# A change to a kernel

A Trainium2 kernel in raw Bass. Each change is traced through the code before it is run; then its result is given, and at the end why.

## The inputs

From the reference program:

~~~python
kernel_name = 'mk_seq_preln_d1_jaxref_r4_785af5'
~~~

The reference program's inputs, by name, type and shape:

~~~text
L0_attn_x: float32 [32, 512, 256]
L0_attn_Wq: float32 [256, 256]
L0_attn_Wk: float32 [256, 256]
L0_attn_Wv: float32 [256, 256]
L0_attn_Wu: float32 [256, 256]
L0_attn_bu: float32 [256]
L0_ffn_W_r: float32 [256, 256]
L0_ffn_W_k: float32 [256, 256]
L0_ffn_W_v: float32 [256, 256]
L0_ffn_mu_r: float32 [256]
L0_ffn_mu_k: float32 [256]
~~~

## The kernel

This version passes the check below. Parts that the changes do not touch are left out, as marked.

~~~python
from contextlib import ExitStack
import concourse.bass as bass
from concourse import mybir
ALU = mybir.AluOpType
ACT = mybir.ActivationFunctionType
AX = mybir.AxisListType
F32 = mybir.dt.float32
F32R = mybir.dt.float32r
BF16 = mybir.dt.bfloat16
P = 128
B, T, C = 32, 512, 256
H, D = 16, 16
HALF = D // 2
CB = C // P
TC = T // P
GH = 4
NG = H // GH
# ... lines 18 to 23 left out
VW = D + 1
# ... lines 25 to 30 left out
class Seq:
    def __init__(self, add, i=None):
        self.add, self.i = add, i
    def plus(self, d):
        return Seq(self.add + d, self.i)
    def active(self):
        return self.i is not None or 0 <= self.add < B
    def index(self, eng):
        return self.add if self.i is None else eng.snap(self.i * 2 + self.add)
    def has(self, per, n):
        return self.i is not None or per * self.add + n > 0
    def count(self, per, n):
        if self.i is None:
            return min(max(per * self.add + n, 0), per * B)
        return self.i * (2 * per) + (per * self.add + n)
def layer_kernel(nc, x, wq, wk, wv, wu, bu, w_r, w_k, w_v, mu_r, mu_k, cos_t, sin_t, out):
    scratch = nc.dram_tensor("parts_scratch", [2, 2, 3 * D, H * T], BF16)
    with ExitStack() as ctx:
        def sb(name, shape, dt=F32):
            return ctx.enter_context(nc.sbuf_tensor(name, shape, dt))
        def sem(name):
# ... lines 52 to 60 stand in the diff
        mhalf = sb("mhalf", [P, 2])
        mu_sb = sb("mu_sb", [P, 2, CB])
        q_st = [sb(f"q_st{n}", [P, H, T], BF16) for n in range(2)]
        k_st = [sb(f"k_st{n}", [P, H, T], BF16) for n in range(2)]
        v_ext = [sb(f"v_ext{n}", [P, TC, H * VW + 32 - VW]) for n in range(2)]
        probs = sb("probs", [P, SLOTS, GH, T])
        xn = sb("xn", [P, TC, C])
        xnT_hi = sb("xnT_hi", [P, CB, T], F32R)
        xnT_lo = sb("xnT_lo", [P, CB, T], F32R)
        stats1 = sb("stats1", [P, TC, 6])
        mv1 = sb("mv1", [P, TC, 2])
        rs1 = sb("rs1", [P, TC])
        nm1 = sb("nm1", [P, TC])
        ve1 = sb("ve1", [P, TC])
        mean1 = sb("mean1", [P, TC])
        rope_t = sb("rope_t", [P, 2, T])
        rot = sb("rot", [P, 2, 2, T])
        parts = sb("parts", [P, 2, 3, 2, T], BF16)
# ... lines 79 to 91 stand in the diff
        nm2 = sb("nm2", [P, TC])
        ve2 = sb("ve2", [P, TC])
        mean2 = sb("mean2", [P, TC])
        mixT = yn[:, :, :].rearrange("p (o c) d -> p o (c d)", o=CB)
        xrT = sb("xrT", [P, CB, T])
        r_hi = sb("r_hi", [P, CB, T], F32R)
        r_lo = sb("r_lo", [P, CB, T], F32R)
        f_hi = sb("f_hi", [P, CB, T], F32R)
        f_lo = sb("f_lo", [P, CB, T], F32R)
        gate = sb("gate", [P, TC, C])
        st_ps = ctx.enter_context(nc.psum_tensor("st_ps", [P, 2, T], F32))
        s_ps = ctx.enter_context(nc.psum_tensor("s_ps", [P, 2, T], F32))
        pv_ps = ctx.enter_context(nc.psum_tensor("pv_ps", [P, 2, T], F32))
        d_ps = ctx.enter_context(nc.psum_tensor("d_ps", [P, 2, T], F32))
        w_qk_in, w_in, c_in, ident_ok, const_ok = sem("w_qk_in"), sem("w_in"), sem("c_in"), sem("ident_ok"), sem("const_ok")
        wT_ready, w_hi_done, wT_done = sem("wT_ready"), sem("w_hi_done"), sem("wT_done")
        x_in, xres_in, parts_out, stack_in = sem("x_in"), sem("xres_in"), sem("parts_out"), sem("stack_in")
        mrow_in, attn_in, out_stored = sem("mrow_in"), sem("attn_in"), sem("out_stored")
        st_ready, s_ready, pv_done = sem("st_ready"), sem("s_ready"), sem("pv_done")
        xT_ready, qk_ready, v_ready = sem("xT_ready"), sem("qk_ready"), sem("v_ready")
        mt_ready, wu_ready, yT_ready = sem("mt_ready"), sem("wu_ready"), sem("yT_ready")
        k_ready, r_ready, o_ready = sem("k_ready"), sem("r_ready"), sem("o_ready")
        exp_done, xn_done, xnT_done = sem("exp_done"), sem("xn_done"), sem("xnT_done")
        v_done, hi_done, lo_done = sem("v_done"), sem("hi_done"), sem("lo_done")
        yn_done, ynT_done = sem("yn_done"), sem("ynT_done")
# ... lines 117 to 122 stand in the diff
        ln1_scale, ln2_scale = sem("ln1_scale"), sem("ln2_scale")
        norm_step, attn_done = sem("norm_step"), sem("attn_done")
        res_done, gated = sem("res_done"), sem("gated")
        qk_done, rope_step = sem("qk_done"), sem("rope_step")
        sub1, sub2 = sem("sub1"), sem("sub2")
# ... lines 128 to 146 stand in the diff
                n -= 2
                if n < 0:
                    n += len(JOBS)
                    b = b.plus(-1)
                if b.i is None and b.add < FIRST:
                    return None
                _, d, _, done, per, k = JOBS[n]
                if b.plus(d).active():
                    return done, b.plus(d).count(per, k)
        def weight_bank(w):
            return (d_ps, st_ps, s_ps, pv_ps)[w // 2][:, w % 2, :]
        def steps(eng, body, first=FIRST):
            for b in range(first, LOOP_FROM):
                body(Seq(b), b % 2)
            with eng.Fori(0, LOOP_PAIRS) as i:
                for par in range(2):
                    body(Seq(LOOP_FROM + par, i), par)
# ... lines 164 to 170 left out
        block = ctx.enter_context(nc.Block())
        @block.sync
        def _(sp):
            sp.dma_start(xn[:, :, :], x[0].rearrange("(c p) d -> p c d", p=P)).then_inc(x_in, 16)
            for w, src in enumerate((wq, wk, wv, wu, w_r, w_k, w_v)):
                sp.dma_start(probs[:, w // GH, w % GH, :].rearrange("p (o c) -> p o c", o=CB),
                             src.rearrange("(o p) c -> p o c", p=P)).then_inc(w_qk_in if w < 2 else w_in, 16)
            sp.dma_start(cos_sb[:, :], cos_t).then_inc(c_in, 16)
            sp.dma_start(sin_sb[:, :], sin_t).then_inc(c_in, 16)
            sp.dma_start(bu_sb[:, :], bu.rearrange("(a c) -> a c", a=1).to_broadcast([P, C])).then_inc(c_in, 16)
# ... lines 181 to 187 left out
            def step(b, par):
# ... lines 189 to 215 left out
                def move_attn(s, g):
                    if not s.active():
                        return
                    sp.wait_ge(attn_done, s.count(4, g + 1))
                    carry_wait(b)
                    if g == 0:
                        if s.plus(-1).has(2, 2):
                            sp.wait_ge(wu_ready, s.plus(-1).count(2, 2))
                    for j in range(GH):
                        row = (g * GH + j) * D
                        sp.dma_start(attnT[row % P:row % P + D, row // P, :],
                                     attn[32 * j:32 * j + D, :]).then_inc(attn_in, 16)
                def move_max(s, g):
                    if not s.active():
                        return
                    sp.wait_ge(msplit, s.count(16, 4 * g + 4))
                    dst = q_st[(s.add) % 2]
                    for m in range(MROWS):
                        sp.dma_start(dst[SROWS + m:SROWS + m + 1, g * GH:(g + 1) * GH, :]
                                     .rearrange("p h (c t) -> p (h c) t", c=TC),
                                     mparts[:, m, :]).then_inc(mrow_in, 16)
                def load_residual():
                    if b.active():
                        n = b.index(sp)
                        if b.plus(-2).has(2, 2):
                            sp.wait_ge(out_done, b.plus(-2).count(2, 2))
                        carry_wait(b)
                        sp.dma_start(y[par][:, :, :], x[n].rearrange("(c p) d -> p c d", p=P)).then_inc(xres_in, 16)
                def load_x():
                    s = b.plus(3)
                    if s.active():
                        n = s.index(sp)
# ... lines 248 to 250 left out
                def store_parts(s, half, t):
                    if s.active():
                        sp.wait_ge(sub2, s.count(2, t + 1))
                        carry_wait(b)
                        if s.plus(-2).has(96, 96):
                            sp.wait_ge(stack_in, s.plus(-2).count(96, 96))
# ... lines 257 to 265 stand in the diff
                move_max(b, 2)
# ... lines 267 to 274 stand in the diff
        @block.gpsimd
        def _(pool):
            nc.gpsimd.memset(ident[:, :], 0.0).then_inc(ident_ok, 1)
            pool.wait_ge(ident_ok, 1)
            nc.gpsimd.affine_select(out=ident[:, :], in_=ident[:, :], compare_op=ALU.not_equal, fill=1.0, base=0,
# ... lines 280 to 283 left out
            def step(b, par):
                def finish():
                    s = b.plus(-2)
                    if s.active():
                        for n in range(2):
                            pool.wait_ge(gated, s.count(2, n + 1))
                            t = gate[:, 2 * n:2 * n + 2, :]
                            nc.gpsimd.tensor_tensor(t, t, y[par][:, 2 * n:2 * n + 2, :], ALU.add).then_inc(out_done, 1)
                def add_bu():
                    s = b.plus(-1)
                    if s.active():
                        pool.wait_ge(xres_in, s.count(16, 16))
                        nc.gpsimd.tensor_tensor(y[1 - par][:, :, :], y[1 - par][:, :, :],
                                                bu_sb[:, :].rearrange("p (a c) -> p a c", a=1)
                                                .to_broadcast([P, TC, C]), ALU.add).then_inc(bu_added, 1)
                def rope_mults(t, r):
                    s = b.plus(2)
                    if s.active() and not first(s):
                        k = 6 * t + 2 * r
                        pool.wait_ge(qk_done, s.count(4, 2 * t + r + 1))
# ... lines 304 to 317 left out
                def rope_sums(t):
                    s = b.plus(2)
                    if s.active() and not first(s):
# ... lines 321 to 324 left out
                        nc.gpsimd.tensor_tensor(rot[:, t, 0, :], rot[:, t, 0, :], rope_t[:, 1, :],
                                                ALU.subtract).then_inc(rope_step, 1)
                def rest1(t):
                    s = b.plus(2)
                    if s.active() and not first(s):
                        pool.wait_ge(hi_done, s.count(2, t + 1))
                        nc.gpsimd.tensor_tensor(rot[:, t, :, :], rot[:, t, :, :], parts[:, t, 0, :, :],
                                                ALU.subtract).then_inc(sub1, 1)
                def rest2(s, t):
                    if s.active() and not first(s):
                        pool.wait_ge(lo_done, s.count(2, t + 1))
                        nc.gpsimd.tensor_tensor(parts[:, t, 2, :, :], rot[:, t, :, :], parts[:, t, 1, :, :],
                                                ALU.subtract).then_inc(sub2, 1)
                def difference(o):
                    s = b.plus(-1)
                    if s.active():
                        pool.wait_ge(ynT_done, s.count(2, o + 1))
                        if s.plus(-1).has(2, o + 1):
                            pool.wait_ge(r_lo_done, s.plus(-1).count(2, o + 1))
                        nc.gpsimd.tensor_tensor(xrT[:, o, :], ynT[:, o, 1:T + 1], ynT[:, o, 0:T],
                                                ALU.subtract).then_inc(diff_done, 1)
                def low_r(o):
                    s = b.plus(-1)
                    if s.active():
# ... lines 349 to 354 stand in the diff
                        pool.wait_ge(f_hi_done, s.count(4, 2 * k + o + 1))
                        nc.gpsimd.tensor_tensor(f_lo[:, o, :], mixT[:, o, :], f_hi[:, o, :],
                                                ALU.subtract).then_inc(f_lo_done, 1)
                def scales(s, n, stat, scale, ve, mean, rs, nm):
                    if s.active():
                        a, z = 2 * n, 2 * n + 2
                        pool.wait_ge(stat, s.count(6, 3 * n + 3))
                        nc.gpsimd.tensor_tensor(rs[:, a:z], ve[:, a:z], mhalf[:, :], ALU.pow).then_inc(scale, 1)
                        pool.wait_ge(scale, s.count(4, 2 * n + 1))
                        nc.gpsimd.tensor_tensor(nm[:, a:z], mean[:, a:z], rs[:, a:z], ALU.mult).then_inc(scale, 1)
                def square(o):
                    s = b.plus(-1)
                    if s.active():
                        pool.wait_ge(relu_done, s.count(2, o + 1))
# ... lines 369 to 375 stand in the diff
                rope_mults(0, 1)
                rope_sums(0)
                difference(0)
                difference(1)
                low_f(0, 0)
                low_f(0, 1)
                rope_mults(1, 0)
                low_r(0)
# ... lines 384 to 395 stand in the diff
            step(Seq(FIRST), FIRST % 2)
            for n in range(2):
                pool.wait_ge(const_ok, 2 * n + 1)
                nc.gpsimd.memset(v_ext[n][:, :, :], 1.0).then_inc(const_ok, 1)
# ... lines 400 to 402 left out
            nc.gpsimd.memset(ynT[:, :, 0:1], 0.0).then_inc(const_ok, 1)
# ... lines 404 to 406 left out
        @block.scalar
        def _(act):
            def step(b, par):
                def v_evac(n):
                    s = b.plus(1)
                    if s.active():
                        act.wait_ge(v_ready, s.count(2, n + 1))
                        if b.plus(-1).has(UNITS, UNITS):
                            act.wait_ge(pv_done, b.plus(-1).count(UNITS, UNITS))
                        nc.scalar.activation(
                            v_ext[1 - par][:, 2 * n:2 * n + 2, 0:H * VW].rearrange("p c (h d) -> p c h d", h=H)[:, :, :, 0:D],
                            d_ps[:, BANK["V", n], :].rearrange("p (c h d) -> p c h d", c=2, h=H), ACT.Copy).then_inc(v_done, 1)
                def xT_evac(n):
                    s = b.plus(2)
                    if s.active():
                        act.wait_ge(xT_ready, s.count(2, n + 1))
                        if s.plus(-1).has(2, 2):
                            act.wait_ge(v_ready, s.plus(-1).count(2, 2))
                        nc.scalar.activation(xnT_hi[:, n, :], d_ps[:, BANK["XT", n], :], ACT.Copy).then_inc(xnT_done, 1)
                def yT_evac(n):
                    s = b.plus(-1)
                    if s.active():
# ... lines 429 to 437 stand in the diff
                            nc.scalar.activation(xn[:, c, :], xn[:, c, :], ACT.Identity, scale=rs1[:, c:c + 1],
                                                 bias=nm1[:, c:c + 1]).then_inc(xn_done, 1)
                def norm2(n):
                    s = b.plus(-1)
                    if s.active():
                        act.wait_ge(ln2_scale, s.count(4, 2 * n + 2))
                        if s.plus(-1).has(4, 4):
                            act.wait_ge(f_lo_done, s.plus(-1).count(4, 4))
                        for c in (2 * n, 2 * n + 1):
                            nc.scalar.activation(yn[:, c, :], y[1 - par][:, c, :], ACT.Identity, scale=rs2[:, c:c + 1],
                                                 bias=nm2[:, c:c + 1]).then_inc(yn_done, 1)
                def qk_evac(t, r):
                    s = b.plus(2)
                    if s.active():
                        act.wait_ge(qk_ready, s.count(4, 2 * t + r + 1))
                        if s.has(12, 6 * t):
                            act.wait_ge(rope_step, s.count(12, 6 * t))
                        nc.scalar.activation(rope_t[:, r, :], d_ps[:, BANK["QK"[t], r], :],
                                             ACT.Copy).then_inc(qk_done, 1)
                def high(t):
                    s = b.plus(2)
                    if s.active():
                        act.wait_ge(rope_step, s.count(12, 6 * t + 6))
                        if s.plus(-1).has(32, 32):
                            act.wait_ge(parts_out, s.plus(-1).count(32, 32))
                        nc.scalar.activation(parts[:, t, 0, :, :], rot[:, t, :, :], ACT.Copy).then_inc(hi_done, 1)
                def middle(s, t):
                    if s.active():
                        act.wait_ge(sub1, s.count(2, t + 1))
                        nc.scalar.activation(parts[:, t, 1, :, :], rot[:, t, :, :], ACT.Copy).then_inc(lo_done, 1)
                def relu(n):
                    s = b.plus(-1)
                    if s.active():
                        act.wait_ge(k_ready, s.count(2, n + 1))
                        act.wait_ge(f_lo_done, s.count(4, n + 1))
                        nc.scalar.activation(mixT[:, n, :], d_ps[:, BANK["FK", n], :], ACT.Relu).then_inc(relu_done, 1)
                def high_r(o):
                    s = b.plus(-1)
                    if s.active():
                        act.wait_ge(shift_done, s.count(4, 3 + o))
# ... lines 478 to 491 stand in the diff
                    nc.scalar.activation(f_hi[:, o, :], mixT[:, o, :], ACT.Copy).then_inc(f_hi_done, 1)
                def tanh(n):
                    s = b.plus(-1)
                    if s.active():
                        act.wait_ge(r_ready, s.count(2, n + 1))
                        if s.has(16, 0):
# ... lines 498 to 517 stand in the diff
                            n = GH * u + j
                            act.wait_ge(st_ready, b.count(SCORES, n + 1))
                            if j == 0:
                                if b.has(UNITS, u - SLOTS + 1):
                                    act.wait_ge(pv_done, b.count(UNITS, u - SLOTS + 1))
                            nc.scalar.activation(probs[:, u % SLOTS, j, :], st_ps[:, n % 2, :], ACT.Exp,
                                                 scale=float(D) ** -0.5).then_inc(exp_done, 1)
                        for f, *args in extras.get((u, j), []):
                            f(*args)
            steps(act, step)
        @block.vector
        def _(dve):
            def turned_weight(w, name):
                dve.wait_ge(wT_ready, w + 1)
                src = weight_bank(w).rearrange("p (o i c) -> p o i c", o=CB, i=CB)
                scale = 0.5 if name == "fv" else 1.0
                def places(tile):
                    for o in range(CB):
                        for i in range(CB):
                            if name in ("q", "k"):
                                yield (src[:, o, i, :].rearrange("p (h i r) -> p r i h", i=HALF, r=2),
# ... lines 539 to 552 stand in the diff
                                                             in1=high[:, r], op0=ALU.mult, op1=ALU.subtract)
                ins.then_inc(wT_done, 1)
            def step(b, par):
                def row_max(u, qc):
                    s, h = row_max_at(b, u)
# ... lines 558 to 561 left out
                def split_max(s, g, half):
                    if not s.active():
                        return
                    m = d_ps[0:GH * TC, BANK["M", g], 0:P]
                    if half == 0:
                        dve.wait_ge(mt_ready, s.count(4, g + 1))
                        if s.has(48 * NG, 48 * g):
                            dve.wait_ge(mrow_in, s.count(48 * NG, 48 * g))
                        nc.vector.tensor_scalar(mparts[:, 0, :], m, -1.0, None, ALU.mult).then_inc(msplit, 1)
                        dve.wait_ge(msplit, s.count(16, 4 * g + 1))
                        nc.vector.scalar_tensor_tensor(out=mres[:, :], in0=m, scalar=-1.0, in1=mparts[:, 0, :],
                                                       op0=ALU.mult, op1=ALU.subtract).then_inc(msplit, 1)
                    else:
                        dve.wait_ge(msplit, s.count(16, 4 * g + 2))
                        nc.vector.tensor_copy(mparts[:, 1, :], mres[:, :]).then_inc(msplit, 1)
                        dve.wait_ge(msplit, s.count(16, 4 * g + 3))
                        nc.vector.tensor_tensor(mparts[:, 2, :], mres[:, :], mparts[:, 1, :],
                                                ALU.subtract).then_inc(msplit, 1)
# ... lines 580 to 591 stand in the diff
                        dve.wait_ge(norm_step, s.count(3 * NG, 3 * g + 2))
                        nc.vector.tensor_tensor(blocks[:, :, 0:D], blocks[:, :, 0:D],
                                                inv[:, :].rearrange("p (k r) -> p k r", r=1)
                                                .to_broadcast([P, T // 32, D]), ALU.mult).then_inc(norm_step, 1)
                    else:
# ... lines 597 to 603 stand in the diff
                        return
                    if n == 0:
                        dve.wait_ge(bu_added, s.count(1, 1))
                    dve.wait_ge(wu_ready, s.count(2, n + 1))
                    t = y[1 - par][:, 2 * n:2 * n + 2, :].rearrange("p c d -> p (c d)")
                    nc.vector.tensor_tensor(t, d_ps[:, BANK["WU", n], :], t, ALU.add).then_inc(res_done, 1)
                def layer_stats(s, n, stage, done, src, stats, mv, ve, nm, used):
                    a, z = 2 * n, 2 * n + 2
                    chunks, per, k = range(a, z), 6, 3 * n
                    if stage == 0:
                        for c in chunks:
                            ins = nc.vector.bn_stats(stats[:, c, :], src[:, c, :])
                        ins.then_inc(done, 1)
# ... lines 617 to 619 left out
                    for c in chunks:
                        ins = nc.vector.bn_aggr(mv[:, c, :], stats[:, c, :])
                    ins.then_inc(done, 1)
                    dve.wait_ge(done, s.count(per, k + 2))
                    if s.plus(-1).has(4, 4):
# ... lines 625 to 627 left out
                def stats1_of(n, stage):
# ... lines 629 to 633 left out
                def stats2_of(n, stage):
                    s = b.plus(-1)
                    if s.active():
                        if stage == 0:
                            dve.wait_ge(res_done, s.count(2, n + 1))
                        layer_stats(s, n, stage, ln2_stat, y[1 - par], stats2, mv2, ve2, mean2, yn_done)
                def split_xnT(n):
                    s = b.plus(2)
                    if s.active():
                        dve.wait_ge(xnT_done, s.count(2, n + 1))
                        nc.vector.tensor_tensor(xnT_lo[:, n, :], d_ps[:, BANK["XT", n], :], xnT_hi[:, n, :],
                                                ALU.subtract).then_inc(xnT_split, 1)
                def shift(n, o):
# ... lines 647 to 652 left out
                    dst = (xrT, mixT)[n]
                    nc.vector.scalar_tensor_tensor(out=dst[:, o, :], in0=xrT[:, o, :], in1=ynT[:, o, 0:T],
                                                   scalar=mu_sb[:, n, o:o + 1], op0=ALU.mult,
                                                   op1=ALU.add).then_inc(shift_done, 1)
                def gate_v(s, n):
                    if s.active():
                        dve.wait_ge(o_ready, s.count(2, n + 1))
                        dve.wait_ge(tanh_done, s.count(2, n + 1))
                        t = gate[:, 2 * n:2 * n + 2, :].rearrange("p c d -> p (c d)")
                        nc.vector.scalar_tensor_tensor(out=t, in0=t, scalar=1.0, in1=d_ps[:, BANK["O", n], :],
                                                       op0=ALU.add, op1=ALU.mult).then_inc(gated, 1)
                def first_rope(t):
# ... lines 665 to 667 left out
                    dve.wait_ge(qk_done, 2 * t + 1)
# ... lines 669 to 671 left out
                    dve.wait_ge(qk_done, 2 * t + 2)
# ... lines 673 to 677 left out
                    nc.vector.tensor_tensor(rot[:, t, 0, :], rot[:, t, 0, :], rope_t[:, 1, :],
                                            ALU.subtract).then_inc(rope_step, 1)
                def first_rest(t, part):
                    if not first(b.plus(2)):
                        return
                    if part == 0:
                        dve.wait_ge(hi_done, t + 1)
                        nc.vector.tensor_tensor(rot[:, t, :, :], rot[:, t, :, :], parts[:, t, 0, :, :],
                                                ALU.subtract).then_inc(sub1, 1)
                    else:
                        dve.wait_ge(lo_done, t + 1)
# ... lines 689 to 718 stand in the diff
                        for f, *args in extras.get((u, qc), []):
                            f(*args)
            step(Seq(FIRST), FIRST % 2)
            for w in range(4):
                turned_weight(w, WEIGHTS[w])
            dve.wait_ge(c_in, 16 * CONSTS)
            step(Seq(FIRST + 1), (FIRST + 1) % 2)
            for w in range(4, 7):
                turned_weight(w, WEIGHTS[w])
            steps(dve, step, FIRST + 2)
        @block.tensor
        def _(pe):
            pe.wait_ge(ident_ok, 2)
            pe.wait_ge(w_qk_in, 16 * 2)
            for w in range(7):
                if w == 2:
                    pe.wait_ge(w_in, 16 * 5)
                src = probs[:, w // GH, w % GH, :].rearrange("p (o c) -> p o c", o=CB)
                for o in range(CB):
                    for i in range(CB):
                        ins = nc.tensor.transpose(weight_bank(w)[:, (o * CB + i) * P:(o * CB + i + 1) * P],
                                                  src[:, o, i * P:(i + 1) * P], ident[:, :])
                ins.then_inc(wT_ready, 1)
            pe.wait_ge(wT_done, 2)
            def step(b, par):
                def score_T(u, j):
# ... lines 745 to 748 left out
                    if c == 0 and j == 0:
                        pe.wait_ge(mrow_in, b.count(48 * NG, 48 * (g + 1)))
                    if b.has(SCORES, n - 1):
                        pe.wait_ge(exp_done, b.count(SCORES, n - 1))
                    nc.tensor.matmul(st_ps[:, n % 2, :], k_st[par][0:SROWS + MROWS, h, c * P:(c + 1) * P],
                                     q_st[par][0:SROWS + MROWS, h, :], start=True, stop=True).then_inc(st_ready, 1)
                def score(u, qc):
# ... lines 756 to 758 left out
                    n, half = h * TC + qc, s.add % 2
                    if n == 0:
                        pe.wait_ge(stack_in, s.count(96, 96))
                        if first(s):
                            pe.wait_ge(wT_done, 7)
                    if s.has(SCORES, n - 1):
                        pe.wait_ge(max_done, s.count(SCORES, n - 1))
                    nc.tensor.matmul(s_ps[:, n % 2, :], q_st[half][0:SROWS, h, qc * P:(qc + 1) * P],
                                     k_st[half][0:SROWS, h, :], start=True, stop=True).then_inc(s_ready, 1)
                def values(s, half, u):
# ... lines 769 to 772 left out
                    if u == 0:
                        pe.wait_ge(v_done, s.count(2, 2))
                    if c == 0 and s.has(3 * NG, 3 * g - 5):
                        pe.wait_ge(norm_step, s.count(3 * NG, 3 * g - 5))
                    for j in range(GH):
                        h = GH * g + j
                        ins = nc.tensor.matmul(pv_ps[32 * j:32 * j + 32, g % 2, :], v_ext[half][:, c, VW * h:VW * h + 32],
                                               probs[:, u % SLOTS, j, :], start=(c == 0), stop=(c == TC - 1))
                    ins.then_inc(pv_done, 1)
# ... lines 782 to 793 left out
                def turn(s, name, n, src, src_done, done):
# ... lines 795 to 798 left out
                    for c in range(TC):
                        ins = nc.tensor.transpose(bank[:, c * P:(c + 1) * P], src[:, c, n * P:(n + 1) * P], ident[:, :])
                    ins.then_inc(done, 1)
                def products(bank, w, x, first, last):
                    for k, (a, z) in enumerate(((0, 0), (0, 1), (1, 0))):
                        ins = nc.tensor.matmul(bank, w[a], x[z], start=first and k == 0, stop=last and k == 2)
                    return ins
                def channel_rows(s, name, n, i, w, src, src_done, per, k, done):
# ... lines 807 to 811 left out
                    ins = products(bank, [t[:, i, n * P:(n + 1) * P] for t in w], [t[:, i, :] for t in src],
                                   i == 0, i == CB - 1)
                    if i == CB - 1:
                        ins.then_inc(done, 1)
                def token_rows(s, name, n, m, w, src, src_done, per, k, done):
                    if not s.active():
                        return
                    bank = open_bank(name, n) if m == 0 else d_ps[:, BANK[name, n], :]
                    if m == 0:
                        pe.wait_ge(src_done, s.count(per, k))
# ... lines 822 to 833 stand in the diff
                    return w_hi[name], w_lo[name]
                def dense(u, half):
                    name = DENSE[u]
                    prev = b.plus(-1)
                    if name == "XT":
                        turn(b.plus(2), "XT", half, xn, xn_done, xT_ready)
                    elif name == "YT":
                        turn(prev, "YT", half, yn, yn_done, yT_ready)
                    elif name[:-1] in ("Q", "K"):
                        channel_rows(b.plus(2), name[0], int(name[1]), half,
                                     weight(name[0].lower()), (xnT_hi, xnT_lo), xnT_split, 2, 2, qk_ready)
                    elif name[:-1] == "FK":
                        channel_rows(prev, "FK", int(name[-1]), half, weight("fk"), (f_hi, f_lo), f_lo_done, 4, 2, k_ready)
                    elif name[:-1] == "V":
# ... lines 848 to 858 stand in the diff
                        score(u, j)
                        if j in (1, 2):
                            dense(u, j - 1)
                    if u == 0:
                        values(b.plus(-1), 1 - par, UNITS - 1)
                    else:
                        values(b, par, u - 1)
# ... lines 866 to 870 left out
            pe.wait_ge(wT_done, 4)
# ... lines 872 to 875 left out
def kernel(**inputs):
# ... lines 877 to 879 left out
    half = C // 2
    theta = (np.float32(1.0) / np.float32(10000.0) ** (np.arange(half, dtype=np.float32) / np.float32(half))).astype(np.float32)
    angle = np.arange(T, dtype=np.float32)[None, :] * theta[:, None]
# ... lines 883 to 894 left out
~~~

## The check

Each version is built for the chip and then run in the instruction-level simulator with its race detector on. The run must end, and the outputs must be finite and agree with the reference within bounds. A version can fail by a data race, a semaphore race, a deadlock, NaN or inf, wrong values, a read of memory that it has not written, or a refusal by the build. The simulator fills memory that was never written with NaN and refuses most reads of bytes that still belong to an earlier tile.

## Change 1, to the kernel above

~~~diff
--- before.py
+++ after.py
@@ -52,9 +52,8 @@
             return ctx.enter_context(nc.semaphore(name))
         ident = sb("ident", [P, P])
         WEIGHTS = ("q", "k", "v", "u", "r", "fk", "fv")
-        wuT = sb("wuT", [P, CB, C])
-        w_hi = {n: sb("w_hi_" + n, [P, CB, C], F32R) for n in WEIGHTS if n != "u"}
-        w_lo = {n: sb("w_lo_" + n, [P, CB, C], F32R) for n in WEIGHTS if n != "u"}
+        w_hi = {n: sb("w_hi_" + n, [P, CB, C], F32R) for n in WEIGHTS}
+        w_lo = {n: sb("w_lo_" + n, [P, CB, C], F32R) for n in WEIGHTS}
         cos_sb = sb("cos_sb", [P, T])
         sin_sb = sb("sin_sb", [P, T])
         bu_sb = sb("bu_sb", [P, C])
@@ -79,13 +78,13 @@
         mx = sb("mx", [P, H * TC])
         mres = sb("mres", [GH * TC, P])
         mparts = sb("mparts", [GH * TC, MROWS, P], BF16)
-        sums = sb("sums", [P, T])
         inv = sb("inv", [P, T // 32])
         attn = sb("attn", [P, T])
         attnT = sb("attnT", [P, CB, T])
         y = [sb(f"y{n}", [P, TC, C]) for n in range(2)]
         yn = sb("yn", [P, TC, C])
         ynT = sb("ynT", [P, CB, T + 1])
+        sums = ynT[:, 0, 1:T + 1]
         stats2 = sb("stats2", [P, TC, 6])
         mv2 = sb("mv2", [P, TC, 2])
         rs2 = sb("rs2", [P, TC])
@@ -117,6 +116,7 @@
         xnT_split = sem("xnT_split")
         r_hi_done, r_lo_done = sem("r_hi_done"), sem("r_lo_done")
         f_hi_done, f_lo_done = sem("f_hi_done"), sem("f_lo_done")
+        a_hi_done, a_lo_done = sem("a_hi_done"), sem("a_lo_done")
         relu_done, tanh_done = sem("relu_done"), sem("tanh_done")
         max_done, msplit = sem("max_done"), sem("msplit")
         ln1_stat, ln2_stat = sem("ln1_stat"), sem("ln2_stat")
@@ -128,19 +128,19 @@
         bu_added, diff_done, shift_done = sem("bu_added"), sem("diff_done"), sem("shift_done")
         ksq_done, out_done = sem("ksq_done"), sem("out_done")
         dve_passed, sp_passed = sem("dve_passed"), sem("sp_passed")
-        JOBS = [("V", 1, 0, v_done, 2, 1), ("V", 1, 1, v_done, 2, 2), ("M", 0, 1, msplit, 16, 6),
-                ("XT", 2, 0, xnT_split, 2, 1), ("XT", 2, 1, xnT_split, 2, 2),
-                ("WU", -1, 0, res_done, 2, 1), ("WU", -1, 1, res_done, 2, 2),
-                ("Q", 2, 0, qk_done, 4, 1), ("M", 0, 2, msplit, 16, 10), ("Q", 2, 1, qk_done, 4, 2),
+        JOBS = [("O", -2, 1, gated, 2, 2), ("V", 1, 0, v_done, 2, 1), ("M", 0, 1, msplit, 16, 6),
+                ("V", 1, 1, v_done, 2, 2), ("XT", 2, 0, xnT_split, 2, 1), ("XT", 2, 1, xnT_split, 2, 2),
+                ("WU", -1, 0, res_done, 2, 1), ("WU", -1, 1, res_done, 2, 2), ("M", 0, 2, msplit, 16, 10),
+                ("Q", 2, 0, qk_done, 4, 1), ("Q", 2, 1, qk_done, 4, 2),
                 ("YT", -1, 0, ynT_done, 2, 1), ("YT", -1, 1, ynT_done, 2, 2),
-                ("K", 2, 0, qk_done, 4, 3), ("K", 2, 1, qk_done, 4, 4), ("M", 0, 3, msplit, 16, 14),
+                ("K", 2, 0, qk_done, 4, 3), ("M", 0, 3, msplit, 16, 14), ("K", 2, 1, qk_done, 4, 4),
                 ("FK", -1, 0, relu_done, 2, 1), ("FK", -1, 1, relu_done, 2, 2),
-                ("R", -1, 0, tanh_done, 2, 1), ("R", -1, 1, tanh_done, 2, 2), ("M", 1, 0, msplit, 16, 2),
-                ("O", -1, 0, gated, 2, 1), ("O", -1, 1, gated, 2, 2)]
+                ("R", -1, 0, tanh_done, 2, 1), ("M", 1, 0, msplit, 16, 2), ("R", -1, 1, tanh_done, 2, 2),
+                ("O", -1, 0, gated, 2, 1)]
         assert len(JOBS) % 2 == 0
         NUMBER = {(name, n): k for k, (name, _, n, *_) in enumerate(JOBS)}
         BANK = {job: k % 2 for job, k in NUMBER.items()}
-        DENSE = ["V0", "V1", "XT", "WU0", "WU1", "Q0", "Q1", "YT", "K0", "K1", "FK0", "FK1", "R0", "R1", "O0", "O1"]
+        DENSE = ["O1", "V0", "V1", "XT", "WU0", "WU1", "Q0", "Q1", "YT", "K0", "K1", "FK0", "FK1", "R0", "R1", "O0"]
         MAX_T = {1: (0, 1), 5: (0, 2), 9: (0, 3), 13: (1, 0)}
         def bank_reader(b, n):
             while True:
@@ -257,9 +257,9 @@
                         sp.dma_start(scratch[half, t].rearrange("(k r i) (h c) -> (i h) (k r) c", k=3, r=2, h=H),
                                      parts[:, t, :, :, :].rearrange("p k r c -> p (k r) c")).then_inc(parts_out, 16)
                 move_attn(b.plus(-1), 3)
-                store_parts(b.plus(1), 1 - par, 1)
                 move_max(b, 1)
                 store_out()
+                store_parts(b.plus(1), 1 - par, 1)
                 load_stacks()
                 load_x()
                 load_residual()
@@ -267,8 +267,8 @@
                 move_attn(b, 0)
                 move_max(b, 3)
                 move_attn(b, 1)
+                move_max(b.plus(1), 0)
                 move_attn(b, 2)
-                move_max(b.plus(1), 0)
                 store_parts(b.plus(2), par, 0)
             steps(sp, step, FIRST + 1)
             sp.wait_ge(out_stored, 16 * B)
@@ -349,6 +349,12 @@
                         pool.wait_ge(r_hi_done, s.count(2, o + 1))
                         nc.gpsimd.tensor_tensor(r_lo[:, o, :], xrT[:, o, :], r_hi[:, o, :],
                                                 ALU.subtract).then_inc(r_lo_done, 1)
+                def low_a(o):
+                    s = b.plus(-1)
+                    if s.active():
+                        pool.wait_ge(a_hi_done, s.count(2, o + 1))
+                        nc.gpsimd.tensor_tensor(f_lo[:, o, :], attnT[:, o, :], f_hi[:, o, :],
+                                                ALU.subtract).then_inc(a_lo_done, 1)
                 def low_f(k, o):
                     s = b.plus(-1)
                     if s.active():
@@ -369,7 +375,9 @@
                         nc.gpsimd.tensor_tensor(mixT[:, o, :], mixT[:, o, :], mixT[:, o, :], ALU.mult).then_inc(ksq_done, 1)
                 finish()
                 add_bu()
+                low_a(0)
                 rest2(b.plus(1), 1)
+                low_a(1)
                 for n in range(2):
                     scales(b.plus(-1), n, ln2_stat, ln2_scale, ve2, mean2, rs2, nm2)
                 rope_mults(0, 0)
@@ -384,12 +392,12 @@
                 low_r(1)
                 rope_mults(1, 1)
                 square(0)
-                for n in range(2):
-                    scales(b.plus(3), n, ln1_stat, ln1_scale, ve1, mean1, rs1, nm1)
+                scales(b.plus(3), 0, ln1_stat, ln1_scale, ve1, mean1, rs1, nm1)
                 rest1(0)
                 square(1)
                 low_f(1, 0)
                 low_f(1, 1)
+                scales(b.plus(3), 1, ln1_stat, ln1_scale, ve1, mean1, rs1, nm1)
                 rope_sums(1)
                 rest2(b.plus(2), 0)
                 rest1(1)
@@ -429,9 +437,11 @@
                         act.wait_ge(yT_ready, s.count(2, n + 1))
                         if s.plus(-1).has(4, 4):
                             act.wait_ge(shift_done, s.plus(-1).count(4, 4))
+                        if b.has(NG, 1):
+                            act.wait_ge(attn_done, b.count(NG, 1))
                         nc.scalar.activation(ynT[:, n, 1:T + 1], d_ps[:, BANK["YT", n], :], ACT.Copy).then_inc(ynT_done, 1)
                 def norm1(n):
-                    s = b.plus(3)
+                    s = b.plus(2)
                     if s.active():
                         act.wait_ge(ln1_scale, s.count(4, 2 * n + 2))
                         for c in (2 * n, 2 * n + 1):
@@ -478,14 +488,20 @@
                         if s.plus(-1).has(2, 2):
                             act.wait_ge(r_ready, s.plus(-1).count(2, 2))
                         nc.scalar.activation(r_hi[:, o, :], xrT[:, o, :], ACT.Copy).then_inc(r_hi_done, 1)
+                def high_a(o):
+                    s = b.plus(-1)
+                    if s.active():
+                        act.wait_ge(attn_in, s.count(64 * NG, 64 * 2 * (o + 1)))
+                        if s.plus(-1).has(2, 2):
+                            act.wait_ge(o_ready, s.plus(-1).count(2, 2))
+                        nc.scalar.activation(f_hi[:, o, :], attnT[:, o, :], ACT.Copy).then_inc(a_hi_done, 1)
                 def high_f(k, o):
                     s = b.plus(-1)
                     if not s.active():
                         return
                     if k == 0:
                         act.wait_ge(shift_done, s.count(4, 1 + o))
-                        if s.plus(-1).has(2, 2):
-                            act.wait_ge(o_ready, s.plus(-1).count(2, 2))
+                        act.wait_ge(wu_ready, s.count(2, 2))
                     else:
                         act.wait_ge(ksq_done, s.count(2, o + 1))
                         act.wait_ge(k_ready, s.count(2, 2))
@@ -498,20 +514,21 @@
                             act.wait_ge(out_stored, s.count(16, 0))
                         nc.scalar.activation(gate[:, 2 * n:2 * n + 2, :].rearrange("p c d -> p (c d)"),
                                              d_ps[:, BANK["R", n], :], ACT.Tanh, scale=0.5).then_inc(tanh_done, 1)
-                extras = {(0, 3): [(v_evac, 0)], (1, 3): [(v_evac, 1)], (2, 2): [(xT_evac, 0)],
-                          (2, 3): [(xT_evac, 1)], (5, 0): [(norm2, 0)], (5, 3): [(qk_evac, 0, 0)],
-                          (6, 0): [(norm2, 1)], (6, 3): [(qk_evac, 0, 1)], (7, 2): [(yT_evac, 0)],
-                          (7, 3): [(yT_evac, 1)], (8, 3): [(qk_evac, 1, 0)], (9, 0): [(high_f, 0, 0)],
-                          (9, 1): [(high_f, 0, 1)], (9, 2): [(high, 0)], (9, 3): [(qk_evac, 1, 1)],
-                          (10, 3): [(relu, 0)], (10, 0): [(high_r, 0)], (10, 1): [(high_r, 1)],
-                          (11, 3): [(relu, 1)], (12, 0): [(high_f, 1, 0)], (12, 3): [(tanh, 0)],
-                          (13, 0): [(high_f, 1, 1)], (13, 3): [(tanh, 1)],
-                          (14, 0): [(middle, b.plus(2), 0)], (14, 2): [(norm1, 0)],
-                          (15, 0): [(high, 1)], (15, 2): [(norm1, 1)], (1, 0): [(middle, b.plus(1), 1)]}
+                extras = {(0, 0): [(norm1, 0)], (1, 0): [(norm1, 1)], (1, 3): [(v_evac, 0)],
+                          (2, 0): [(middle, b.plus(1), 1)], (2, 1): [(high_a, 0)], (2, 3): [(v_evac, 1)],
+                          (3, 1): [(high_a, 1)], (3, 2): [(xT_evac, 0)], (3, 3): [(xT_evac, 1)],
+                          (6, 0): [(norm2, 0)], (6, 3): [(qk_evac, 0, 0)],
+                          (7, 2): [(norm2, 1)], (7, 3): [(qk_evac, 0, 1)], (8, 2): [(yT_evac, 0)],
+                          (8, 3): [(yT_evac, 1)], (9, 3): [(qk_evac, 1, 0)], (10, 0): [(high_f, 0, 0)],
+                          (10, 1): [(high_f, 0, 1)], (10, 2): [(high, 0)], (10, 3): [(qk_evac, 1, 1)],
+                          (11, 1): [(high_r, 0)], (11, 3): [(relu, 0)], (12, 0): [(high_r, 1)],
+                          (12, 3): [(relu, 1)], (13, 0): [(high_f, 1, 0)], (13, 3): [(tanh, 0)],
+                          (14, 0): [(high_f, 1, 1)], (14, 3): [(tanh, 1)],
+                          (15, 0): [(middle, b.plus(2), 0)], (15, 2): [(high, 1)]}
                 if first(b.plus(2)):
                     extras[15, 3] = [(middle, b.plus(2), 1)]
                 elif first(b.plus(1)):
-                    del extras[1, 0]
+                    del extras[2, 0]
                 for u in range(UNITS):
                     for j in range(GH):
                         if b.active():
@@ -539,14 +556,9 @@
                                        tile[:, i, :].rearrange("p (r i h) -> p r i h", r=2, h=H)[:, :, :, o * 8:o * 8 + 8])
                             else:
                                 yield src[:, o, i, :], tile[:, i, o * P:(o + 1) * P]
-                if name == "u":
-                    for block, dst in places(wuT):
-                        ins = nc.vector.tensor_copy(dst, block)
-                    ins.then_inc(wT_done, 1)
-                    return
                 for block, dst in places(w_hi[name]):
                     nc.vector.tensor_scalar(dst, block, scale, None, ALU.mult).then_inc(w_hi_done, 1)
-                dve.wait_ge(w_hi_done, 4 * (w - (w > WEIGHTS.index("u"))) + 4)
+                dve.wait_ge(w_hi_done, 4 * w + 4)
                 for (block, dst), (_, high) in zip(places(w_lo[name]), places(w_hi[name])):
                     for r in range(2) if name in ("q", "k") else (slice(None),):
                         ins = nc.vector.scalar_tensor_tensor(out=dst[:, r], in0=block[:, r], scalar=scale,
@@ -580,12 +592,14 @@
                 def normalise(s, g, stage):
                     if not s.active():
                         return
-                    blocks = sums[:, :].rearrange("p (k r) -> p k r", r=32)
+                    blocks = sums.rearrange("p (k r) -> p k r", r=32)
                     if stage == 0:
                         dve.wait_ge(pv_done, s.count(UNITS, TC * (g + 1)))
                         if s.has(NG, g):
                             dve.wait_ge(attn_done, s.count(NG, g))
-                        nc.vector.transpose(sums[:, :], pv_ps[:, g % 2, :]).then_inc(norm_step, 1)
+                        if g == 1 and s.plus(-1).has(4, 4):
+                            dve.wait_ge(shift_done, s.plus(-1).count(4, 4))
+                        nc.vector.transpose(sums, pv_ps[:, g % 2, :]).then_inc(norm_step, 1)
                     elif stage == 1:
                         dve.wait_ge(norm_step, s.count(3 * NG, 3 * g + 1))
                         nc.vector.reciprocal(inv[:, :], blocks[:, :, D]).then_inc(norm_step, 1)
@@ -597,7 +611,7 @@
                         dve.wait_ge(norm_step, s.count(3 * NG, 3 * g + 3))
                         if s.has(64 * NG, 64 * g):
                             dve.wait_ge(attn_in, s.count(64 * NG, 64 * g))
-                        nc.vector.transpose(attn[:, :], sums[:, :]).then_inc(attn_done, 1)
+                        nc.vector.transpose(attn[:, :], sums).then_inc(attn_done, 1)
                 def residual(n):
                     s = b.plus(-1)
                     if not s.active():
@@ -689,30 +703,30 @@
                         nc.vector.tensor_tensor(parts[:, t, 2, :, :], rot[:, t, :, :], parts[:, t, 1, :, :],
                                                 ALU.subtract).then_inc(sub2, 1)
                 prev, nxt = b.plus(-1), b.plus(1)
-                extras = {(1, 0): [(normalise, prev, 3, 0)], (1, 1): [(normalise, prev, 3, 1)],
+                extras = {(0, 0): [(gate_v, b.plus(-2), 0)], (0, 3): [(gate_v, b.plus(-2), 1)],
+                          (1, 0): [(normalise, prev, 3, 0)], (1, 1): [(normalise, prev, 3, 1)],
                           (1, 2): [(normalise, prev, 3, 2)],
-                          (2, 0): [(split_max, b, 1, 0)], (2, 1): [(split_max, b, 1, 1)],
-                          (2, 3): [(split_xnT, 0)], (3, 0): [(split_xnT, 1)], (3, 3): [(residual, 0)],
-                          (4, 0): [(stats2_of, 0, 0)], (4, 1): [(stats2_of, 0, 1)],
-                          (4, 3): [(residual, 1)], (5, 0): [(stats2_of, 1, 0)], (5, 1): [(stats2_of, 1, 1)],
+                          (2, 1): [(split_max, b, 1, 0)], (2, 2): [(split_max, b, 1, 1)],
+                          (3, 3): [(split_xnT, 0)], (4, 0): [(split_xnT, 1)], (4, 3): [(residual, 0)],
+                          (5, 0): [(stats2_of, 0, 0)], (5, 1): [(stats2_of, 0, 1)], (5, 3): [(residual, 1)],
                           (6, 0): [(split_max, b, 2, 0)], (6, 1): [(split_max, b, 2, 1)],
-                          (7, 1): [(stats1_of, 0, 0)], (7, 3): [(stats1_of, 0, 1)],
-                          (5, 3): [(normalise, b, 0, 0)], (6, 2): [(normalise, b, 0, 1)],
-                          (6, 3): [(normalise, b, 0, 2)],
-                          (8, 3): [(shift, 1, 0)], (9, 0): [(shift, 1, 1)],
-                          (9, 2): [(shift, 0, 0)], (9, 3): [(shift, 0, 1)],
-                          (10, 0): [(split_max, b, 3, 0)], (10, 1): [(split_max, b, 3, 1)],
-                          (11, 0): [(stats1_of, 1, 0)], (11, 2): [(stats1_of, 1, 1)],
+                          (6, 2): [(stats2_of, 1, 0)], (6, 3): [(stats2_of, 1, 1)],
+                          (7, 0): [(normalise, b, 0, 0)], (7, 1): [(normalise, b, 0, 1)],
+                          (7, 2): [(normalise, b, 0, 2)],
+                          (8, 1): [(stats1_of, 0, 0)], (8, 3): [(stats1_of, 0, 1)],
+                          (9, 3): [(shift, 1, 0)], (10, 0): [(shift, 1, 1)],
+                          (10, 1): [(split_max, b, 3, 0)], (10, 2): [(split_max, b, 3, 1)],
+                          (11, 0): [(shift, 0, 0)], (11, 2): [(shift, 0, 1)],
                           (12, 0): [(normalise, b, 1, 0)], (12, 1): [(normalise, b, 1, 1)],
                           (12, 2): [(normalise, b, 1, 2)],
-                          (13, 0): [(normalise, b, 2, 0)], (13, 1): [(normalise, b, 2, 1)],
-                          (13, 2): [(normalise, b, 2, 2)],
-                          (14, 0): [(split_max, nxt, 0, 0)], (14, 1): [(split_max, nxt, 0, 1)],
-                          (14, 3): [(gate_v, prev, 0)], (15, 3): [(gate_v, prev, 1)]}
+                          (13, 0): [(stats1_of, 1, 0)], (13, 2): [(stats1_of, 1, 1)],
+                          (14, 1): [(split_max, nxt, 0, 0)], (14, 2): [(split_max, nxt, 0, 1)],
+                          (15, 0): [(normalise, b, 2, 0)], (15, 1): [(normalise, b, 2, 1)],
+                          (15, 2): [(normalise, b, 2, 2)]}
                 if first(b.plus(2)):
-                    extras[4, 0] = [(first_rope, 0), (first_rope, 1), (first_rest, 0, 0)]
+                    extras[5, 0] = [(first_rope, 0), (first_rope, 1), (first_rest, 0, 0)]
+                    extras[7, 3] = extras.pop((8, 1)) + extras.pop((8, 3)) + extras.pop((13, 0)) + extras.pop((13, 2))
                     extras[8, 0] = [(first_rest, 0, 1), (first_rest, 1, 0), (first_rest, 1, 1)]
-                    extras[7, 3] += extras.pop((11, 0)) + extras.pop((11, 2))
                 for u in range(UNITS):
                     for qc in range(TC):
                         row_max(u, qc)
@@ -822,12 +836,8 @@
                     c = 2 * n + m
                     for i in range(CB):
                         out_half = bank[:, m * C:(m + 1) * C]
-                        if name == "WU":
-                            ins = nc.tensor.matmul(out_half, src[:, i, c * P:(c + 1) * P], w[:, i, :],
-                                                   start=(i == 0), stop=(i == CB - 1))
-                        else:
-                            ins = products(out_half, [t[:, i, c * P:(c + 1) * P] for t in src],
-                                           [t[:, i, :] for t in w], i == 0, i == CB - 1)
+                        ins = products(out_half, [t[:, i, c * P:(c + 1) * P] for t in src],
+                                       [t[:, i, :] for t in w], i == 0, i == CB - 1)
                     if m == 1:
                         ins.then_inc(done, 1)
                 def weight(name):
@@ -848,11 +858,11 @@
                         token_rows(b.plus(1), "V", int(name[-1]), half, weight("v"), (xnT_hi, xnT_lo),
                                    xnT_split, 2, 2, v_ready)
                     elif name[:-1] == "WU":
-                        token_rows(prev, "WU", int(name[-1]), half, wuT, attnT, attn_in, 64 * NG, 64 * NG, wu_ready)
+                        token_rows(prev, "WU", int(name[-1]), half, weight("u"), (f_hi, f_lo), a_lo_done, 2, 2, wu_ready)
                     elif name[:-1] == "R":
                         token_rows(prev, "R", int(name[-1]), half, weight("r"), (r_hi, r_lo), r_lo_done, 2, 2, r_ready)
                     elif name[:-1] == "O":
-                        token_rows(prev, "O", int(name[-1]), half, weight("fv"), (f_hi, f_lo), f_lo_done, 4, 4, o_ready)
+                        token_rows(b.plus(-2) if name == "O1" else prev, "O", int(name[-1]), half, weight("fv"), (f_hi, f_lo), f_lo_done, 4, 4, o_ready)
                 for u in range(UNITS):
                     for j in range(GH):
                         score_T(u, j)
~~~

### Trace

1. Hunks in order.
- wuT goes; w_hi and w_lo gain "u".
- sums becomes `ynT[:, 0, 1:T + 1]`.
- a_hi_done and a_lo_done are new.
- JOBS and DENSE are rotated: O1 moves to unit 0 of the next step, batch b-2.
- SP order: store_parts comes after store_out, and move_max(b+1,0) before move_attn(b,2).
- Pool gains low_a, and scales for ln1 is split in two.
- ACT: yT_evac gains a wait on attn_done; norm1 handles b+2 in place of b+3; high_a is new; high_f k=0 waits on wu_ready; extras move.
- DVE: "u" takes the hi/lo route; normalise gains a shift_done wait; extras move.
- PE: WU uses products over (f_hi, f_lo).

2. Space. wuT (2048 bytes per partition) and sums (2048) leave; w_hi_u and w_lo_u (2048 each) come. Net zero. Two more semaphores are far from the 256 on the core, of which some are reserved.

3. turned_weight for "u". The old wait subtracted one past "u" because "u" gave no w_hi_done. Each of the seven weights now gives CB*CB = 4, so `4 * w + 4` is 4, 8, ..., 28. wT_done still rises once per weight, so PE's waits for 2, 4 and 7 keep their meaning. `places` puts "u" at `tile[:, i, o * P:(o + 1) * P]`, as for wuT. Both tiles are fully written.

4. Does sums overwrite live ynT? Step b, on DVE: normalise(b,0) at unit 7, shifts of b-1 at (9,3) to (11,2), normalise(b,1) at 12, (b,2) at 15, (b,3) at the next step's unit 1. ACT writes ynT for b-1 at (8,2) and (8,3).
- ACT write after the g=0 use: `act.wait_ge(attn_done, b.count(NG, 1))`, 4b+1, which follows the last read of sums for g=0.
- g=1 write after the ynT readers: `dve.wait_ge(shift_done, s.plus(-1).count(4, 4))`, 4(b-1)+4 = 4b. Pool's difference comes before its shift.
- g=0 of b follows g=3 of b-1 on DVE, with attn_done 4b between.
- Trip b=0: has(4,4) on batch -1 gives 0 > 0, no wait, and no shift exists yet. Trip b=32: 129 is clamped to 128, which batch 31 g=3 supplies at (1,2).
Column 0, the zero memset, lies outside 1:T+1. All four uses are ordered.

5. Is f_hi/f_lo safe with two tenants? For batch s: high_a, low_a, WU, high_f(0), low_f(0), FK, high_f(1), low_f(1), O0, O1 in the next step.
- high_a waits on o_ready of s-1 at 2(s-1)+2, so O1 has read both tiles; O1 is unit 0 and high_a is at (2,1).
- low_a follows a_hi_done. WU waits `a_lo_done, 2, 2`.
- high_f k=0 waits on wu_ready 2s+2; low_f follows f_hi_done. k=1 waits on k_ready.
Every overwrite has a wait.

6. attnT and attn_in. high_a(0) waits for 256s+128 and reads rows 0-127, which groups 0 and 1 fill. The skill's DMA page warns that increments of two transfers in flight can mix. Could group 2 fill the count early? normalise's final stage for g=2 waits `attn_in` at 256s+128 before giving attn_done, and move_attn waits on attn_done. Groups never overlap, so the count is exact. The next batch's g=0 move waits on wu_ready, which follows a_lo_done and so both readers.

7. JOBS against PE issue order. Units: O1 | V0, M1 | V1 | XT0, XT1 | WU0 | WU1, M2 | Q0 | Q1 | YT0, YT1 | K0, M3 | K1 | FK0 | FK1 | R0, M0 | R1 | O0. That equals the list if the max transpose follows dense within units 1, 5, 9, 13, as the former list also implies; the call itself is left out. The length is 22, so parity wraps evenly. Readers by position:
- M1 (2) waits on O1: gate_v(b-2,1) at (0,3).
- V1 (3) on V0: ACT (1,3). XT0 (4) on M1: DVE (2,1). XT1 (5) on V1: ACT (2,3).
- WU0 and WU1 on the splits at (3,3), (4,0). M2 (8) on (4,3). Q0 on (5,3). Q1 on M2: (6,0).
- YT on qk_evac (6,3), (7,3); K0 and M3 on ynT (8,2), (8,3); K1 on (9,3).
- FK0 on M3: (10,1). FK1 on (10,3). R0 on (11,3), M0 on (12,3), R1 on (13,3), O0 on M0: (14,1).
- Next step: O1 on R1's tanh (14,3), V0 on O0's gate_v at (0,0).
Each reader sits earlier than its writer's unit. No bank is shared without a wait.

8. Deadlock between queues. SP in step b wants DVE at (1,2), (2,2), then out_done, sub2, ..., (6,1), (7,2), (10,2), (12,2), (14,2), (15,2): the DVE order. Pool: finish wants (0,3); low_a(0) wants ACT (2,1); rest2 wants middle at (2,0); low_a(1) wants (3,1), which wants group 3 of b-1, the first SP item. ln2 scales want DVE (5,1) and (6,3); norm2 sits at (6,0) and (7,2). square(0) wants (11,3); high_f(1,0) wants ksq at (13,0); scales(b+3,1) wants DVE (13,2). low_r wants (11,1) and (12,0), after shifts at (11,0) and (11,2). PE's pv reuse wants norm_step 3g-5: g=0 of the next batch wants 7, given at (15,0); g=3 wants 4, given at (12,0). No cycle.

9. norm1 one step later. Batch 0 has stats at b=-3 and norm1 at b=-2 (0,0), before XT in unit 3. rs1 and nm1 for b+3 are written after ln1_stat; DVE's layer_stats is passed its `used` semaphore, whose wait line is left out, but `if s.plus(-1).has(4, 4)` asks for all four of the previous batch. norm1 of b+2 at (0,0) and (1,0) precedes stats stage 1 at (8,3).

10. Warm-up at b=-2. DVE: first_rope and first_rest(0,0) at (5,0), after split_xnT at (4,0). qk_evac(1,0) needs rope_step 6, which first_rope(0) gives; high(0) at (10,2) needs the same; first_rope(1) then gets qk_done 3 and 4. first_rest(0,1) needs middle at (15,0), high(1) comes at (15,2), middle 1 at (15,3). The popped keys (8,1), (8,3), (13,0), (13,2) exist. At b=-1, `del extras[2, 0]` removes only middle. The chain completes.

11. Drain. O1 and gate_v for batch 31 need step 33; finish already used b-2 through the same `steps`, whose tail is left out. tanh of b-1 in step b still waits out_stored 16(b-1), so gate is not overwritten before batch b-2 is stored. In step 33 high_a is inactive.

12. Numbers and legality. WU takes lhsT from f tiles and rhs from weights, three products, start only at i==0, k==0, as R does. The second half's start clears written-bits of its bank after the first half is finished, which the skill's PSUM page treats as harmless to data. Pool's low_a touches only SBUF. sums starts 4 bytes in, aligned for fp32.

13. Weighing. No fault was found. The riskiest access is normalise writing sums over ynT, closed by the shift_done wait at g == 1 and the attn_done wait in yT_evac. What remains open is hidden code: carry_wait, the steps tail and the max transpose call. The forecast is a pass.

Verdict before the run: it passes the check (chance of passing: 84 in 100).

### Result

The version passed the check.

## Why change 1 passed

A near version deadlocked:

~~~text
DeadlockException: Deadlock detected!
simulate(): machine quiescent with 13 timeline(s) still parked — deadlock:
  Core 0: DVE waits for ACT, ACT waits for PE, PE waits for DVE.
  The program has branches, so an instruction said to be still to come may never run.
  Core 0: DVE is stuck at I-3778 (TensorTensor, kernel.py:683): qk_done (Sem154) is 0 and must be >= 1. ACT I-1426 (Activation, kernel.py:465) would add 1, but ACT is stuck at it; 31 more instructions would add to it.
[cut]
~~~

From that version to this one:

~~~diff
--- before.py
+++ after.py
@@ -725,5 +725,5 @@
                           (15, 2): [(normalise, b, 2, 2)]}
                 if first(b.plus(2)):
-                    extras[4, 0] = [(first_rope, 0), (first_rope, 1), (first_rest, 0, 0)]
+                    extras[5, 0] = [(first_rope, 0), (first_rope, 1), (first_rest, 0, 0)]
                     extras[7, 3] = extras.pop((8, 1)) + extras.pop((8, 3)) + extras.pop((13, 0)) + extras.pop((13, 2))
                     extras[8, 0] = [(first_rest, 0, 1), (first_rest, 1, 0), (first_rest, 1, 1)]
~~~

The place that could most easily have broken is the warm-up patch of the DVE table. Assigning to a dictionary key replaces its list; that is a rule of Python. The rotated table puts `(split_xnT, 1)` at `(4, 0)`. The passing version writes `extras[5, 0] = [(first_rope, 0), (first_rope, 1), (first_rest, 0, 0)]`, and so replaces only `(stats2_of, 0, 0)`. That entry works on `b.plus(-1)`, inactive in the step where `first(b.plus(2))` holds, so nothing is lost.

The near version kept `extras[4, 0] =`, the key of the old table, where `stats2_of` then stood. In the new table that deletes `split_xnT(1)` for batch 0, and xnT_split stops at 1. The Q rows are passed `xnT_split, 2, 2`, so PE likely waits for 2 (the wait line is left out). No qk_ready follows, ACT's `qk_evac` stops, and DVE stands in `first_rope(0)` at `dve.wait_ge(qk_done, 2 * t + 1)`. The message fits that: qk_done is 0 and must be >= 1, DVE waits for ACT, ACT for PE, PE for DVE; the semaphore PE waits for is not in the part printed. The two versions differ in that key alone.

In the passing version `split_xnT(1)` at `(4, 0)` runs before `first_rope` at `(5, 0)`, so the Q rows can start.

On a chip. No chip run of this version is shown, and a pass in the simulator leaves that open.

The trace in hindsight. Step 10 decided it: it puts first_rope at (5,0), "after split_xnT at (4,0)", and follows qk_done, rope_step, hi_done and lo_done to the end. It checked that the popped keys exist, but did not ask which entry each assigned key replaces; here (5,0) loses an inert stats2_of, and (7,3) and (8,0) are empty. The weighing named sums over ynT as the riskiest access, not this one. The pass settles for the simulator the doubts about carry_wait, the tail of `steps` and the max transpose call. Steps 7, 9 and 11 rested in part on those or other left-out lines.

To carry over. When a schedule table is rotated and a warm-up branch assigns to fixed keys of it, look up what each key holds in the new table and check that every replaced entry is inactive in that step.
